# A change to a kernel

A Trainium2 kernel in raw Bass. Each change is traced through the code before it is run; then its result is given, and at the end why.

## The inputs

From the reference program:

~~~python
kernel_name = 'mk_metaformer_d2_conv_nchw128_r2_4f5443'
~~~

The reference program's inputs, by name, type and shape:

~~~text
x: float32 [16, 64, 36, 100]
L0_conv_w_d: float32 [64, 64, 1, 9]
L0_conv_w_u: float32 [64, 64, 1, 9]
L0_conv_w_r: float32 [64, 64, 9, 1]
L0_conv_w_l: float32 [64, 64, 9, 1]
L0_ffn_gate_w: float32 [32, 64]
L0_ffn_gate_b: float32 [32]
L0_ffn_weight1: float32 [32, 65, 256]
L0_ffn_weight2: float32 [32, 257, 64]
L1_conv_w_d: float32 [64, 64, 1, 9]
L1_conv_w_u: float32 [64, 64, 1, 9]
L1_conv_w_r: float32 [64, 64, 9, 1]
L1_conv_w_l: float32 [64, 64, 9, 1]
L1_ffn_W: float32 [64, 64]
L1_ffn_V: float32 [64, 64]
L1_ffn_gamma: float32 [64]
L1_ffn_beta: float32 [64]
~~~

## The kernel

This version passes the check below. Parts that the changes do not touch are left out, as marked.

~~~python
import concourse.bass as bass
from concourse import mybir
from contextlib import ExitStack
B, C, H, W = 16, 64, 36, 100
HB = B // 2
S = H * W
HP, WP = H // 2, W // 2
SLOT = S // 2
HALF = (HB + 1) * SLOT
KT = 9
OFFS = (0, -2, -1, 1, 2)
NO = len(OFFS)
CH_ROWS = 4
CH = CH_ROWS * W
NCH = H // CH_ROWS
RING = 3
E, D1, HID, D2, TOPK = 32, C + 1, 256, 257, 8
NG = 4
TC = 120
NTC = S // TC
EDGE = 2
SPLIT_TAPS = 2 * 2 * NO * 128
SPLIT_LINES = 4 * HB * (WP + 2 * EDGE)
SEG = 30
BODY = 4
EPS_C, EPS_T, EPS_BN = 1e-6, 1e-5, 1e-5
GONE = -3e38
def metaformer(nc, x, conv_w, gate_w, gate_b, weight1, weight2, rnn_w, rnn_v, gamma, beta, out, t_dram, x1_dram, x2_dram):
    fp32 = mybir.dt.float32
    ALU = mybir.AluOpType
    ACT = mybir.ActivationFunctionType
    ds = bass.ds
    with ExitStack() as ctx:
        def sb(name, shape):
            return ctx.enter_context(nc.sbuf_tensor(name, shape, fp32))
        def sem(name):
            return ctx.enter_context(nc.semaphore(name))
        img = sb("img", [128, 2 * HALF])
        with nc.sbuf_tensor("split", [128, SPLIT_TAPS + SPLIT_LINES], mybir.dt.float32r) as split:
            pass
        xl = sb("xl", [128, 2 * S])
        ring = sb("ring", [128, RING * CH])
        sums = sb("sums", [128, RING * CH])
        sq = sb("sq", [128, 2 * CH])
        rstd = sb("rstd", [128, CH])
        pick = sb("pick", [128, 254])
        spread = sb("spread", [128, 5 * 128])
# ... lines 48 to 61 left out
        wbd = sb("wbd", [128, 128])
        gb = sb("gb", [64, 2])
        bns = sb("bns", [128, NG * 2 * NCH * 6])
# ... lines 65 to 69 left out
        PS = [ctx.enter_context(nc.psum_tensor(f"ps{i}", [128, 512], fp32)) for i in range(8)]
        def half(buf, h):
            return buf[h * 64:(h + 1) * 64]
# ... lines 73 to 86 left out
        def line_pairs(h, part, d=0):
            return split_line(h, part)[:, :, EDGE + d:EDGE + d + WP]
# ... lines 89 to 93 left out
        def w2_at(c, e):
            return slots[:, 1, 1 + 2 * (2 * c + e // 16), (e % 16) * C:(e % 16 + 1) * C]
# ... lines 96 to 118 left out
        ln = [Norm(f"ln{i}") for i in range(4)]
# ... lines 120 to 130 left out
        ew_dma, hid_mm, hid_act, eo_mm, outt_ready, lh_zero, lh_tr, lh_ready, lhg_ready = (
            sem(n) for n in ("ew_dma", "hid_mm", "hid_act", "eo_mm", "outt_ready", "lh_zero", "lh_tr", "lh_ready", "lhg_ready"))
# ... lines 133 to 139 left out
        STEPS = [H - 1, H - 2, W - 1, W - 2]
        LINES0 = [1, H, 2 * H - 1, 2 * H + W - 2]
        STEPS0 = [0, H - 1, 2 * H - 3, 2 * H + W - 4]
        LINES = 2 * H + 2 * W - 4
        assert LINES == LINES0[3] + STEPS[3]
        def nat(t):
            v = t if len(t.shape) == 3 else t.rearrange("b c h w -> b c (h w)")
            return v.rearrange("(h b) c t -> h c b t", h=2)
        def nat_all(t):
            return t.rearrange("b c t -> c b t")
        def rows_view(p, h):
            return img[p[0]:p[1], h * HALF:(h + 1) * HALF].rearrange("p (b r j) -> p b r j", r=H, j=WP)
        def cols_view(p, h):
            return img[p[0]:p[1], h * HALF:(h + 1) * HALF].rearrange("p (b r j) -> p b r j", r=W, j=HP)
        LOW, HIGH, ALL = (0, 64), (64, 128), (0, 128)
        SIDE = (LOW, HIGH)
# ... lines 156 to 168 left out
        SRC = [nat(x), nat(x), nat(t_dram), nat(x1_dram)]
        DST = [None, nat(t_dram), nat(x1_dram), nat(x2_dram)]
        EPS = [EPS_C, EPS_T, EPS_C, EPS_T]
        N2 = 2 * NCH
        PER = N2 // RING
        def unit(i, g, v):
            return 2 * g + v if i != 2 else g * -2 + (HB - 1 - v)
        def stat_rows(n):
            return n % 4, 2 * (n // 4)
        def token_pieces(k):
            a, b = k * CH, (k + 1) * CH
            if b <= SLOT:
                return [(0, 0, a, CH)]
            if a >= SLOT:
                return [(0, 1, a - SLOT, CH)]
            return [(0, 0, a, SLOT - a), (SLOT - a, 1, 0, b - SLOT)]
        def slot_tokens(z, b, a, m):
            return slots[:, z, ds(b, 1), a:a + m].rearrange("p b t -> p (b t)")
        def whole(b):
            return slots[:, :, ds(b, 1), :].rearrange("p z b t -> p z (b t)")
        spare = slots[:, :, HB, :]
        def own(eng):
            eng.sem_inc(passed, 1)
        NIT = S // (BODY * SEG)
        HIT = NIT // 2
        block = ctx.enter_context(nc.Block())
        def sp_norm(sp, i, meanwhile=None):
            st = ln[i]
            def turn(g, meanwhile=None):
                units = [sp.snap(unit(i, g, v)) if not isinstance(g, int) else unit(i, g, v) for v in range(2)]
                def chunk(t, n):
                    v, k = n // NCH, n % NCH
                    return t[:, :, ds(units[v], 1), k * CH:(k + 1) * CH].rearrange("h c b t -> h c (b t)")
                def place(buf, n):
                    r = n % RING
                    return buf[:, r * CH:(r + 1) * CH]
                for n in range(RING):
                    sp.dma_start(place(ring, n), chunk(SRC[i], n)).then_inc(st.loaded[n % RING], 16)
                for n in range(N2):
                    if DST[i] is None:
                        sp.wait_ge(st.centred, g * N2 + (n + 1))
                        own(sp)
                    else:
                        sp.wait_ge(st.summed, g * N2 + (n + 1))
                        sp.dma_start(chunk(DST[i], n), place(sums, n)).then_inc(st.stored[n % RING], 16)
                    m = n + RING
                    if m < N2:
                        sp.dma_start(place(ring, m), chunk(SRC[i], m)).then_inc(st.loaded[m % RING], 16)
                if meanwhile:
                    meanwhile()
                if DST[i] is not None:
                    for r in range(RING):
                        sp.wait_ge(st.stored[r], 16 * (g * PER + PER))
                own(sp)
            with sp.Fori(0, NG if meanwhile is None else NG - 1) as g:
                turn(g)
            if meanwhile:
                turn(NG - 1, meanwhile)
        def load_w1(sp, part):
            z, b = [(0, 1), (0, 3), (0, 5), (0, 7), (0, 8)][part]
            e0 = 7 * part
            n = min(7, E - e0)
            sp.dma_start(slots[0:D1, z, b, 0:n * HID].rearrange("p (e h) -> p e h", e=n),
                         weight1[e0:e0 + n].rearrange("e d h -> d e h")).then_inc(ew_dma, 16)
        def load_w2(sp, part):
            c, e0 = part // 2, 16 * (part % 2)
            sp.dma_start(slots[:, 1, 1 + 2 * part, 0:16 * C].rearrange("p (e o) -> p e o", e=16),
                         weight2[e0:e0 + 16, c * 128:(c + 1) * 128, :].rearrange("e p o -> p e o")).then_inc(ew_dma, 16)
        def early_weights(sp):
            sp.wait_ge(ln[1].copied, 2 * NG)
            for part in range(1, 4):
                load_w1(sp, part)
                load_w2(sp, part)
            sp.wait_ge(prob_ready, 2 * NG)
            load_w1(sp, 0)
            load_w2(sp, 0)
# ... lines 245 to 319 left out
        def pe_taps(pe, l):
            pe.wait_ge(wdma[l], 64)
            wk = wraw.rearrange("p (a i k) -> p a k i", a=2, k=KT)
            for a in range(2):
                for k in range(KT):
                    if a == 1 and k % 4 == 0:
                        pe.wait_ge(wcp[l], k // 4 + 1)
                    last = pe.transpose(PS[4 + k // 4][0:64, (k % 4) * 128:(k % 4 + 1) * 128], wk[:, a, k, :], ident[:, :])
                    if k % 4 == 3 or k == KT - 1:
                        last.then_inc(wtr[l], 1)
        def pe_norm(pe, i, before=None, after=None, ending=None):
            st = ln[i]
            source = sums if DST[i] is not None else ring
            with pe.Fori(0, NG) as g:
                for n in range(N2 + 2):
                    if n < N2:
                        r = n % RING
                        if before:
                            for m in ((0, 1) if n == 0 else (n + 1,)):
                                if m < N2:
                                    before(g, m)
                        if i == 0:
                            pe.wait_ge(st.loaded[r], 16 * (g * PER + (n // RING + 1)))
                        else:
                            pe.wait_ge(st.summed, g * N2 + (n + 1))
                        if n >= RING:
                            pe.wait_ge(st.kept, g * N2 + (n - RING + 1))
                        pe.matmul(PS[r][:, 0:CH], centre[:, :], source[:, r * CH:(r + 1) * CH], start=True, stop=True
                                  ).then_inc(st.centred, 1)
                    if n >= 2:
                        m = n - 2
                        q, p = stat_rows(m)
                        c0 = 126 - 32 * q - p
                        pe.wait_ge(st.squared, g * N2 + (m + 1))
                        pe.matmul(PS[3][:, 0:CH], pick[:, c0:c0 + 128], sq[:, (m % 2) * CH:(m % 2 + 1) * CH],
                                  start=(m == 0), stop=(m == N2 - 1)).then_inc(st.var, 1)
                pe.wait_ge(st.rstd, g + 1)
                for n in range(N2 + 2):
                    if n < N2:
                        q, p = stat_rows(n)
                        if n >= RING:
                            pe.wait_ge(st.normed, g * N2 + (n - RING + 1))
                        pe.matmul(PS[n % RING][:, 0:CH], spread[32 * q:32 * q + 32, p * 64:p * 64 + 128],
                                  rstd[32 * q:32 * q + 32, :], start=True, stop=True).then_inc(st.spread, 1)
                    if n >= 2 and after:
                        after(g, n - 2)
                pe.wait_ge(st.normed, g * N2 + N2)
                if ending:
                    ending(g)
                own(pe)
        def pe_rows(pe, l, k):
            def step(s, banks):
                for h in range(2):
                    acc = banks[h][:, 0:HB * WP].rearrange("p (b j) -> p b j", b=HB)
                    def products(tap_part, line_part):
                        for d in OFFS:
                            t0 = (k * NO + d + 2) * 128
                            ins = pe.matmul(acc, taps_part[tap_part][:, t0:t0 + 128], line_pairs(h, line_part, d),
                                            start=(tap_part == line_part == 0 and d == OFFS[0]),
                                            stop=(line_part == 1 and d == OFFS[-1]))
                        return ins
                    pe.wait_ge(hi[l][h], s + LINES0[k])
                    products(0, 0)
                    products(1, 0)
                    pe.wait_ge(lo[l][h], s + LINES0[k])
                    products(0, 1).then_inc(conv[l][h], 1)
            each_step(pe, k, step)
        def pe_columns(pe, l, k):
            view, s0, src, _, pairs = shape_of(k)
            with pe.Fori(0, STEPS[k]) as s:
                at = pe.snap(src(s))
                for h in range(2):
                    acc = PS[h][:, 0:HB * pairs].rearrange("p (b j) -> p b j", b=HB)
                    v = view(ALL, h)
                    pe.wait_ge(state[l][h], s + LINES0[k])
                    for n, d in enumerate(OFFS):
                        lo, hi = max(0, -d), min(pairs, pairs - d)
                        last = pe.matmul(acc[:, :, lo:hi], taps[:, (k * NO + d + 2) * 128:(k * NO + d + 3) * 128],
                                         v[:, s0:s0 + HB, ds(at, 1), lo + d:hi + d].rearrange("p b r j -> p b (r j)"),
                                         start=(n == 0), stop=(n == NO - 1))
                    last.then_inc(conv[l][h], 1)
        def pe_layer(pe, l):
            pe.wait_ge(taps_lo[l], 1)
            pe_rows(pe, l, 0)
            pe_rows(pe, l, 1)
            pe_columns(pe, l, 2)
            pe_columns(pe, l, 3)
        def logits(pe, g, n):
            if n < NCH:
                return
            k = n - NCH
            if k >= 2:
                pe.wait_ge(ln[1].taken, g * NCH + (k - 1))
            pe.wait_ge(ln[1].normed, g * N2 + (n + 1))
            for v in range(2):
                last = pe.matmul(PS[5 + k % 2][:, 0:CH], gate[:, v * 128:(v + 1) * 128],
                                 xl[:, v * S + k * CH:v * S + (k + 1) * CH], start=(v == 0), stop=(v == 1))
            last.then_inc(ln[1].mixed, 1)
        def pooling(pe, g):
            for c in range(NTC + 1):
                if c in (0, NTC // 2):
                    pe.wait_ge(prob_ready, g * 2 + (c // (NTC // 2) + 1))
                    own(pe)
                if c < NTC:
                    bank = PS[5 + c % 2]
                    if c >= 2:
                        pe.wait_ge(tt_ready[c % 2], g * (NTC // 2) + c // 2)
                    pe.transpose(bank[0:TC, 0:128], slots[:, c // (NTC // 2), HB, (c % (NTC // 2)) * TC:(c % (NTC // 2) + 1) * TC], ident[:, :])
                    for v in range(2):
                        last = pe.transpose(bank[0:TC, 128 + v * 128:256 + v * 128],
                                            xl[:, v * S + c * TC:v * S + (c + 1) * TC], ident[:, :])
                    last.then_inc(transposed, 1)
                if c >= 1:
                    m = c - 1
                    pe.wait_ge(tt_ready[m % 2], g * (NTC // 2) + (m // 2 + 1))
                    o = (m % 2) * 384
                    for v in range(2):
                        last = pe.matmul(PS[v][:, 0:64], tt[:, o + 128 + v * 128:o + 256 + v * 128],
                                         tt[:, o + v * 64:o + (v + 1) * 64], start=(m == 0), stop=(m == NTC - 1))
                    last.then_inc(pool_mm, 1)
            pe.wait_ge(pool_read, g + 1)
        def mixture(pe, g, n):
            v, k = n // NCH, n % NCH
            if n == 0:
                pe.wait_ge(lhg_ready, g + 1)
            if n >= 2:
                pe.wait_ge(ln[2].summed, g * N2 + (n - 1))
            for o, z, a, m in token_pieces(k):
                last = pe.matmul(PS[5 + n % 2][:, o:o + m], lhg[:, (1 - v) * 128:(2 - v) * 128],
                                 slot_tokens(z, (HB - 2) - 2 * g, a, m), start=True, stop=True)
            last.then_inc(ln[2].mixed, 1)
        def rnn_input(pe, g, n):
            v, k = n // NCH, n % NCH
            if n >= 2:
                pe.wait_ge(ln[3].taken, g * N2 + (n - 1))
            pe.wait_ge(ln[3].normed, g * N2 + (n + 1))
            for o, z, a, m in token_pieces(k):
                last = pe.matmul(PS[5 + n % 2][:, o:o + m], wbd[:, :], slot_tokens(z, 2 * g + v, a, m), start=True, stop=True)
            last.then_inc(ln[3].mixed, 1)
        def fill_input(pe, bank, h, z, t0, s, c0, w, first):
            acc = PS[bank][0:64, 0:SEG * B].rearrange("p (t b) -> p b t", b=B)
            images = img[:, :].rearrange("p (z n) -> p z n", z=2)[:, ds(z, 1), s * SEG:s * SEG + HB * SLOT]
            tok = images.rearrange("p z (b t) -> p (z b) t", b=HB)[:, :, ds(t0 + c0, w)]
            pe.matmul(acc[:, h * HB:(h + 1) * HB, c0:c0 + w], wsc[h], tok, start=first, stop=True, skip_group_check=True)
        @block.tensor
        def _(pe):
# ... lines 466 to 481 left out
            pe_norm(pe, 1, after=lambda g, n: logits(pe, g, n), ending=lambda g: pooling(pe, g))
# ... lines 483 to 505 left out
            pe_norm(pe, 2, before=lambda g, n: mixture(pe, g, n))
            pe_layer(pe, 1)
            pe.wait_ge(rnn_w_ready, 1)
            pe_norm(pe, 3, after=lambda g, n: rnn_input(pe, g, n))
            pe.wait_ge(bn_dve, 1)
            pe.matmul(PS[7][:, 0:1], fold[:, :], bnm[:, 0:1], start=True, stop=True).then_inc(bn_pe, 1)
            pe.wait_ge(bn_dve, 2)
            pe.matmul(PS[7][:, 2:3], fold[:, :], bnm[:, 3:4], start=True, stop=True).then_inc(bn_pe, 1)
            pe.wait_ge(bn_dve, 3)
            pe.transpose(PS[7][0:64, 64:128], wrow, ident[0:64, 0:64])
# ... lines 516 to 545 left out
        def act_relayout(act, l):
            relayout(act, l, 1, lambda o, a: act.activation(o, a, ACT.Copy))
        def relayout(eng, l, h, move):
            eng.wait_ge(state[l][h], LINES0[2] - 1)
            eng.wait_ge(lo[l][h], LINES0[2] - 1)
            eng.sem_inc(relaid[l][h], 1)
            with eng.Fori(0, HB) as b:
                eng.wait_ge(relaid[l][h], b + 1)
                own(eng)
                for hp in range(2):
                    for wp in range(2):
                        dst = cols_view(SIDE[hp], h)[:, ds(b, 1), wp::2, :].rearrange("p b w j -> p (b w) j")
                        src = rows_view(SIDE[wp], h)[:, ds(b + 1, 1), hp::2, :].rearrange("p b r j -> p j (b r)")
                        last = move(dst, src)
                last.then_inc(relaid[l][h], 1)
            eng.wait_ge(relaid[l][h], HB + 1)
            eng.sem_inc(state[l][h], 1)
        def act_norm(act, i, copy=False, ending=None):
            st = ln[i]
            ahead = copy and not ending
            def natural(g, v, piece):
                h, hp = piece // 2, piece % 2
                dst = half(xl, h)[:, v * S:(v + 1) * S].rearrange("p (r w) -> p r w", w=W)[:, hp::2, :]
                src = cols_view(SIDE[hp], h)[:, ds(unit(i, g, v), 1), :, :].rearrange("p b w j -> p j (b w)")
                ins = act.activation(dst, src, ACT.Copy)
                if piece == 3:
                    ins.then_inc(st.copied, 1)
            def first_pair(g):
                for piece in range(4):
                    natural(g, 0, piece)
            def turn(g, final=False):
                if copy and not ahead:
                    first_pair(g)
                for n in range(N2):
                    act.wait_ge(st.kept, g * N2 + (n + 1))
                    if n >= 2:
                        act.wait_ge(st.var, g * N2 + (n - 1))
                    act.activation(sq[:, (n % 2) * CH:(n % 2 + 1) * CH], xl[:, n * CH:(n + 1) * CH], ACT.Square
                                   ).then_inc(st.squared, 1)
                    if copy and n in (1, 3, 5, 7):
                        natural(g, 1, n // 2)
                act.wait_ge(st.var, g * N2 + N2)
                act.activation(rstd[:, :], PS[3][:, 0:CH], ACT.Sqrt, bias=eps[:, i:i + 1]).then_inc(st.std, 1)
                if ending:
                    ending(g)
                elif copy:
                    if not final:
                        act.wait_ge(st.normed, g * N2 + NCH)
                        own(act)
                        first_pair(g + 1)
                    act.wait_ge(st.normed, g * N2 + N2)
                    own(act)
            if ahead:
                first_pair(0)
                with act.Fori(0, NG - 1) as g:
                    turn(g)
                turn(NG - 1, final=True)
            else:
                with act.Fori(0, NG) as g:
                    turn(g)
        def take_logits(act, g, k):
            act.wait_ge(ln[1].mixed, g * NCH + (k + 1))
            for o, z, a, m in token_pieces(k):
                last = act.activation(spare[:, z, a:a + m], PS[5 + k % 2][:, o:o + m], ACT.Identity, bias=gbias[:, 0:1])
            last.then_inc(ln[1].taken, 1)
        def route(act, g):
            for k in range(NCH):
# ... lines 613 to 628 left out
        def sums_stored(eng, g):
            for r in range(RING):
                eng.wait_ge(ln[1].stored[r], 16 * (g * PER + PER))
            own(eng)
        def take_transposed(eng, g, c, move):
            eng.wait_ge(transposed, g * NTC + (c + 1))
            if c >= 2:
                eng.wait_ge(pool_mm, g * NTC + (c - 1))
            move(tt[:, (c % 2) * 384:(c % 2 + 1) * 384], PS[5 + c % 2][0:TC, 0:384]).then_inc(tt_ready[c % 2], 1)
        @block.scalar
        def _(act):
# ... lines 640 to 655 left out
            act_norm(act, 3, copy=True)
# ... lines 657 to 669 left out
        def dve_taps(dve, l):
            for a in range(2):
                for j, (k0, k1) in enumerate(((0, 4), (4, 8), (8, 9))):
                    dve.wait_ge(wtr[l], a * 3 + j + 1)
                    dve.tensor_copy(wt[:, a, k0:k1, :, :],
                                    PS[4 + j][0:64, 0:(k1 - k0) * 128].rearrange("p (k s o) -> p k s o", s=2, o=64)
                                    ).then_inc(wcp[l], 1)
            dve.wait_ge(wcp[l], 6)
            for q in range(4):
                for ip in range(2):
                    for op in range(2):
                        d0, d1 = (-2, 2) if ip == op else (-1, 2) if ip < op else (-2, 1)
                        k0 = 2 * d0 + 4 + ip - op
                        dst = half(taps, ip)[:, q * NO * 128:(q + 1) * NO * 128].rearrange("p (d o c) -> p d o c", d=NO, o=2)
                        last = dve.tensor_copy(dst[:, d0 + 2:d1 + 3, op, :], wt[:, q // 2, k0:k0 + 2 * (d1 - d0) + 1:2, q % 2, :])
            last.then_inc(taps_ready[l], 1)
            dve.wait_ge(taps_ready[l], 1)
        def dve_norm(dve, i, later=None, ending=None):
            st = ln[i]
            with dve.Fori(0, NG) as g:
                units = [dve.snap(unit(i, g, v) + 1) for v in range(2)]
                for n in range(N2 + 1):
                    if n < N2 and i > 0:
                        v, k, r = n // NCH, n % NCH, n % RING
                        rc = ring[:, r * CH:(r + 1) * CH]
                        dve.wait_ge(st.loaded[r], 16 * (g * PER + (n // RING + 1)))
                        if n >= RING:
                            dve.wait_ge(st.stored[r], 16 * (g * PER + n // RING))
                        if i == 2:
                            dve.wait_ge(st.mixed, g * N2 + (n + 1))
                            add = PS[5 + n % 2][:, 0:CH]
                        else:
                            dve.wait_ge(st.copied, g * 2 + (v + 1))
                            add = xl[:, v * S + k * CH:v * S + (k + 1) * CH]
                        dve.tensor_tensor(sums[:, r * CH:(r + 1) * CH], add, rc, ALU.add).then_inc(st.summed, 1)
                    if n >= 1:
                        m = n - 1
                        dve.wait_ge(st.centred, g * N2 + (m + 1))
                        dve.tensor_copy(xl[:, m * CH:(m + 1) * CH], PS[m % RING][:, 0:CH]).then_inc(st.kept, 1)
                dve.wait_ge(st.std, g + 1)
                dve.reciprocal(rstd[:, :], rstd[:, :]).then_inc(st.rstd, 1)
                for n in range(N2 + 2):
                    if n < N2:
                        v, k = n // NCH, n % NCH
                        xc, rs = xl[:, n * CH:(n + 1) * CH], PS[n % RING][:, 0:CH]
                        dve.wait_ge(st.spread, g * N2 + (n + 1))
                        if i in (0, 2):
                            for h in range(2):
                                for wp in range(2):
                                    dst = rows_view(SIDE[wp], h)[:, ds(units[v], 1), k * CH_ROWS:(k + 1) * CH_ROWS, :]
                                    parity = (lambda t: half(t, h).rearrange("p (r j e) -> p r j e", j=WP, e=2)[:, :, :, wp])
                                    last = dve.tensor_tensor(dst.rearrange("p b r j -> p (b r) j"), parity(xc), parity(rs), ALU.mult)
                        elif i == 1:
                            last = dve.tensor_tensor(xc, xc, rs, ALU.mult)
                        else:
                            for o, z, a, c in token_pieces(k):
                                last = dve.tensor_tensor(slot_tokens(z, 2 * g + v, a, c), xc[:, o:o + c], rs[:, o:o + c], ALU.mult)
                        last.then_inc(st.normed, 1)
                    if n >= 2 and later:
                        later(g, n - 2)
                if ending:
                    ending(g)
        def dve_route(dve, g):
            dve.wait_ge(ln[1].taken, g * NCH + NCH)
            own(dve)
            dve.max(top8[:, :], spare).then_inc(top_max, 1)
            dve.wait_ge(top_max, g + 1)
            dve.tensor_scalar(stat[:, 0:1], top8[:, 0:1], -1.0, None, ALU.mult).then_inc(top_found, 1)
            other = slots[:, :, 1, :]
            dve.match_replace(other, top8[:, :], spare, GONE).then_inc(replaced, 1)
# ... lines 740 to 747 left out
            def scale(z):
                dve.wait_ge(kept_top, g * 2 + (z + 1))
                if z == 0:
                    dve.wait_ge(inverse, g + 1)
                own(dve)
                dve.tensor_scalar(spare[:, z], spare[:, z], stat[:, 2:3], None, ALU.mult).then_inc(prob_ready, 1)
# ... lines 754 to 769 left out
            def step(s, banks):
                at = target(s) if isinstance(s, int) else dve.snap(target(s))
                for h in range(2):
                    acc = banks[h][:, 0:HB * WP].rearrange("p (b j) -> p b j", b=HB)
                    line = rows_view(ALL, h)[:, 1:1 + HB, ds(at, 1), :].rearrange("p b r j -> p b (r j)")
                    dve.wait_ge(conv[l][h], s + (STEPS0[k] + 1))
                    own(dve)
                    dve.scalar_tensor_tensor(out=line_pairs(h, 0), in0=acc, scalar=0.0, in1=line, op0=ALU.max, op1=ALU.add
                                             ).then_inc(hi[l][h], 1)
                    dve.scalar_tensor_tensor(out=line, in0=acc, scalar=0.0, in1=line, op0=ALU.max, op1=ALU.add
                                             ).then_inc(state[l][h], 1)
                    split_low(dve, l, h, line, s + (LINES0[k] + 1))
            each_step(dve, k, step)
        def dve_columns(dve, l, k):
            view, s0, _, target, pairs = shape_of(k)
            with dve.Fori(0, STEPS[k]) as s:
                at = dve.snap(target(s))
                for h in range(2):
                    acc = PS[h][:, 0:HB * pairs].rearrange("p (b j) -> p b j", b=HB)
                    line = view(ALL, h)[:, s0:s0 + HB, ds(at, 1), :].rearrange("p b r j -> p b (r j)")
                    dve.wait_ge(conv[l][h], s + (STEPS0[k] + 1))
                    dve.scalar_tensor_tensor(out=line, in0=acc, scalar=0.0, in1=line, op0=ALU.max, op1=ALU.add
                                             ).then_inc(state[l][h], 1)
# ... lines 793 to 811 left out
        def bn_take(dve, g, n):
            dve.wait_ge(ln[3].mixed, g * N2 + (n + 1))
            dve.bn_stats(bns[:, ds(g * (N2 * 6) + n * 6, 6)], PS[5 + n % 2][:, 0:CH]).then_inc(ln[3].taken, 1)
        @block.vector
        def _(dve):
# ... lines 817 to 845 left out
            dve_norm(dve, 3, later=lambda g, n: bn_take(dve, g, n))
            def link(ins, n):
                ins.then_inc(bn_step, 1)
                dve.wait_ge(bn_step, n)
            dve.wait_ge(ln[3].taken, NG * N2)
            dve.bn_aggr(bnm[:, 0:2], bns[:, :]).then_inc(bn_dve, 1)
            dve.wait_ge(bn_pe, 1)
            link(dve.tensor_tensor(bnm[:, 2:3], bnm[:, 0:1], PS[7][:, 0:1], ALU.subtract), 1)
# ... lines 854 to 878 left out
_INS = ['x', 'L0_conv_w_d', 'L0_conv_w_u', 'L0_conv_w_r', 'L0_conv_w_l', 'L0_ffn_gate_w', 'L0_ffn_gate_b', 'L0_ffn_weight1',
        'L0_ffn_weight2', 'L1_conv_w_d', 'L1_conv_w_u', 'L1_conv_w_r', 'L1_conv_w_l', 'L1_ffn_W', 'L1_ffn_V', 'L1_ffn_gamma',
        'L1_ffn_beta']
_OUTS = [((B, C, H, W), 'float32')]
def kernel(**inputs):
# ... lines 884 to 889 left out
    for name in _INS:
        v = _np.ascontiguousarray(inputs[name])
        arrays[f"in_{name}_dram"] = v
        a[name] = nc.dram_tensor(f"in_{name}_dram", v.shape, _mybir.dt.from_np(v.dtype), kind="ExternalInput").ap()
    outs = [nc.dram_tensor(f"out_{i}_dram", shape, _mybir.dt.from_np(_np.dtype(dtype)), kind="ExternalOutput").ap()
            for i, (shape, dtype) in enumerate(_OUTS)]
    scratch = [nc.dram_tensor(f"{n}_dram", (B, C, S), _mybir.dt.float32, kind="Internal").ap() for n in ("t", "x1", "x2")]
# ... lines 897 to 902 left out
~~~

## The check

Each version is built for the chip and then run in the instruction-level simulator with its race detector on. The run must end, and the outputs must be finite and agree with the reference within bounds. A version can fail by a data race, a semaphore race, a deadlock, NaN or inf, wrong values, a read of memory that it has not written, or a refusal by the build. The simulator fills memory that was never written with NaN and refuses most reads of bytes that still belong to an earlier tile.

## Change 1, to the kernel above

~~~diff
--- before.py
+++ after.py
@@ -137,6 +137,7 @@
         passed = sem("passed")
         step_mm, step_y, seg_done, x2_in, added, out_st = (
             sem(n) for n in ("step_mm", "step_y", "seg_done", "x2_in", "added", "out_st"))
+        SPREAD = (PS[4], PS[7])
         STEPS = [H - 1, H - 2, W - 1, W - 2]
         LINES0 = [1, H, 2 * H - 1, 2 * H + W - 2]
         STEPS0 = [0, H - 1, 2 * H - 3, 2 * H + W - 4]
@@ -170,9 +171,32 @@
         DST = [None, nat(t_dram), nat(x1_dram), nat(x2_dram)]
         EPS = [EPS_C, EPS_T, EPS_C, EPS_T]
         N2 = 2 * NCH
-        PER = N2 // RING
-        def unit(i, g, v):
-            return 2 * g + v if i != 2 else g * -2 + (HB - 1 - v)
+        def index(u, k):
+            g, d, v = u
+            return g * N2 + (d * N2 + v * NCH + k)
+        def ring_use(u, k):
+            g, d, v = u
+            return g * (N2 // RING) + (d * N2 + v * NCH + k) // RING
+        def units_before(u):
+            g, d, v = u
+            return g * 2 + (2 * d + v)
+        def batch(i, u):
+            g, d, v = u
+            return g * 2 + (2 * d + v) if i != 2 else g * -2 + (HB - 1 - 2 * d - v)
+        def pipeline(eng, i, phase, ending=None):
+            if i == 1:
+                with eng.Fori(0, NG) as g:
+                    phase(None, (g, 0, 0))
+                    phase((g, 0, 0), (g, 0, 1))
+                    phase((g, 0, 1), None)
+                    ending(g)
+            else:
+                phase(None, (0, 0, 0))
+                with eng.Fori(0, NG - 1) as g:
+                    phase((g, 0, 0), (g, 0, 1))
+                    phase((g, 0, 1), (g, 1, 0))
+                phase((NG - 1, 0, 0), (NG - 1, 0, 1))
+                phase((NG - 1, 0, 1), None)
         def stat_rows(n):
             return n % 4, 2 * (n // 4)
         def token_pieces(k):
@@ -194,36 +218,34 @@
         block = ctx.enter_context(nc.Block())
         def sp_norm(sp, i, meanwhile=None):
             st = ln[i]
-            def turn(g, meanwhile=None):
-                units = [sp.snap(unit(i, g, v)) if not isinstance(g, int) else unit(i, g, v) for v in range(2)]
+            def turn(g, final=False):
+                at = [batch(i, (g, v // 2, v % 2)) for v in range(2 if final else 3)]
+                if not final:
+                    at = [sp.snap(b) for b in at]
                 def chunk(t, n):
                     v, k = n // NCH, n % NCH
-                    return t[:, :, ds(units[v], 1), k * CH:(k + 1) * CH].rearrange("h c b t -> h c (b t)")
-                def place(buf, n):
+                    return t[:, :, ds(at[v], 1), k * CH:(k + 1) * CH].rearrange("h c b t -> h c (b t)")
+                for n in range(N2):
                     r = n % RING
-                    return buf[:, r * CH:(r + 1) * CH]
-                for n in range(RING):
-                    sp.dma_start(place(ring, n), chunk(SRC[i], n)).then_inc(st.loaded[n % RING], 16)
-                for n in range(N2):
                     if DST[i] is None:
                         sp.wait_ge(st.centred, g * N2 + (n + 1))
                         own(sp)
                     else:
                         sp.wait_ge(st.summed, g * N2 + (n + 1))
-                        sp.dma_start(chunk(DST[i], n), place(sums, n)).then_inc(st.stored[n % RING], 16)
-                    m = n + RING
-                    if m < N2:
-                        sp.dma_start(place(ring, m), chunk(SRC[i], m)).then_inc(st.loaded[m % RING], 16)
-                if meanwhile:
-                    meanwhile()
-                if DST[i] is not None:
-                    for r in range(RING):
-                        sp.wait_ge(st.stored[r], 16 * (g * PER + PER))
-                own(sp)
-            with sp.Fori(0, NG if meanwhile is None else NG - 1) as g:
+                        sp.dma_start(chunk(DST[i], n), sums[:, r * CH:(r + 1) * CH]).then_inc(st.stored[r], 16)
+                    if not final or n + RING < N2:
+                        sp.dma_start(ring[:, r * CH:(r + 1) * CH], chunk(SRC[i], n + RING)).then_inc(st.loaded[r], 16)
+            for r in range(RING):
+                sp.dma_start(ring[:, r * CH:(r + 1) * CH],
+                             SRC[i][:, :, batch(i, (0, 0, 0)), r * CH:(r + 1) * CH]).then_inc(st.loaded[r], 16)
+            with sp.Fori(0, NG - 1) as g:
                 turn(g)
+            turn(NG - 1, final=True)
             if meanwhile:
-                turn(NG - 1, meanwhile)
+                meanwhile()
+            if DST[i] is not None:
+                for r in range(RING):
+                    sp.wait_ge(st.stored[r], 16 * NG * (N2 // RING))
         def load_w1(sp, part):
             z, b = [(0, 1), (0, 3), (0, 5), (0, 7), (0, 8)][part]
             e0 = 7 * part
@@ -235,7 +257,7 @@
             sp.dma_start(slots[:, 1, 1 + 2 * part, 0:16 * C].rearrange("p (e o) -> p e o", e=16),
                          weight2[e0:e0 + 16, c * 128:(c + 1) * 128, :].rearrange("e p o -> p e o")).then_inc(ew_dma, 16)
         def early_weights(sp):
-            sp.wait_ge(ln[1].copied, 2 * NG)
+            sp.wait_ge(ln[1].copied, NG * N2)
             for part in range(1, 4):
                 load_w1(sp, part)
                 load_w2(sp, part)
@@ -330,43 +352,43 @@
         def pe_norm(pe, i, before=None, after=None, ending=None):
             st = ln[i]
             source = sums if DST[i] is not None else ring
-            with pe.Fori(0, NG) as g:
-                for n in range(N2 + 2):
-                    if n < N2:
+            def phase(b, a):
+                for n in range(NCH + 2):
+                    if a and n < NCH:
                         r = n % RING
                         if before:
                             for m in ((0, 1) if n == 0 else (n + 1,)):
-                                if m < N2:
-                                    before(g, m)
+                                if m < NCH:
+                                    before(a, m)
                         if i == 0:
-                            pe.wait_ge(st.loaded[r], 16 * (g * PER + (n // RING + 1)))
+                            pe.wait_ge(st.loaded[r], (ring_use(a, n) + 1) * 16)
                         else:
-                            pe.wait_ge(st.summed, g * N2 + (n + 1))
+                            pe.wait_ge(st.summed, index(a, n + 1))
                         if n >= RING:
-                            pe.wait_ge(st.kept, g * N2 + (n - RING + 1))
+                            pe.wait_ge(st.kept, index(a, n - RING + 1))
                         pe.matmul(PS[r][:, 0:CH], centre[:, :], source[:, r * CH:(r + 1) * CH], start=True, stop=True
                                   ).then_inc(st.centred, 1)
-                    if n >= 2:
+                    if b and n < NCH:
+                        if n == 0:
+                            pe.wait_ge(st.rstd, units_before(b) + 1)
+                        q, p = stat_rows(n)
+                        if n >= 2:
+                            pe.wait_ge(st.normed, index(b, n - 1))
+                        pe.matmul(SPREAD[n % 2][:, 0:CH], spread[32 * q:32 * q + 32, p * 64:p * 64 + 128],
+                                  rstd[32 * q:32 * q + 32, :], start=True, stop=True).then_inc(st.spread, 1)
+                    if a and n >= 2:
                         m = n - 2
                         q, p = stat_rows(m)
                         c0 = 126 - 32 * q - p
-                        pe.wait_ge(st.squared, g * N2 + (m + 1))
-                        pe.matmul(PS[3][:, 0:CH], pick[:, c0:c0 + 128], sq[:, (m % 2) * CH:(m % 2 + 1) * CH],
-                                  start=(m == 0), stop=(m == N2 - 1)).then_inc(st.var, 1)
-                pe.wait_ge(st.rstd, g + 1)
-                for n in range(N2 + 2):
-                    if n < N2:
-                        q, p = stat_rows(n)
-                        if n >= RING:
-                            pe.wait_ge(st.normed, g * N2 + (n - RING + 1))
-                        pe.matmul(PS[n % RING][:, 0:CH], spread[32 * q:32 * q + 32, p * 64:p * 64 + 128],
-                                  rstd[32 * q:32 * q + 32, :], start=True, stop=True).then_inc(st.spread, 1)
-                    if n >= 2 and after:
-                        after(g, n - 2)
-                pe.wait_ge(st.normed, g * N2 + N2)
-                if ending:
-                    ending(g)
-                own(pe)
+                        j = (a[2] * NCH + m) % 2
+                        pe.wait_ge(st.squared, index(a, m + 1))
+                        if m == 0 and b:
+                            pe.wait_ge(st.std, units_before(b) + 1)
+                        pe.matmul(PS[3][:, 0:CH], pick[:, c0:c0 + 128], sq[:, j * CH:(j + 1) * CH],
+                                  start=(m == 0), stop=(m == NCH - 1)).then_inc(st.var, 1)
+                    if b and n >= 2 and after:
+                        after(b, n - 2)
+            pipeline(pe, i, phase, ending)
         def pe_rows(pe, l, k):
             def step(s, banks):
                 for h in range(2):
@@ -404,13 +426,13 @@
             pe_rows(pe, l, 1)
             pe_columns(pe, l, 2)
             pe_columns(pe, l, 3)
-        def logits(pe, g, n):
-            if n < NCH:
+        def logits(pe, u, k):
+            g, _, v = u
+            if v == 0:
                 return
-            k = n - NCH
             if k >= 2:
                 pe.wait_ge(ln[1].taken, g * NCH + (k - 1))
-            pe.wait_ge(ln[1].normed, g * N2 + (n + 1))
+            pe.wait_ge(ln[1].normed, index(u, k + 1))
             for v in range(2):
                 last = pe.matmul(PS[5 + k % 2][:, 0:CH], gate[:, v * 128:(v + 1) * 128],
                                  xl[:, v * S + k * CH:v * S + (k + 1) * CH], start=(v == 0), stop=(v == 1))
@@ -438,23 +460,25 @@
                                          tt[:, o + v * 64:o + (v + 1) * 64], start=(m == 0), stop=(m == NTC - 1))
                     last.then_inc(pool_mm, 1)
             pe.wait_ge(pool_read, g + 1)
-        def mixture(pe, g, n):
-            v, k = n // NCH, n % NCH
+        def mixture(pe, u, k):
+            g, d, v = u
+            n = v * NCH + k
             if n == 0:
-                pe.wait_ge(lhg_ready, g + 1)
+                pe.wait_ge(lhg_ready, g + (d + 1))
             if n >= 2:
-                pe.wait_ge(ln[2].summed, g * N2 + (n - 1))
+                pe.wait_ge(ln[2].summed, index(u, k - 1))
             for o, z, a, m in token_pieces(k):
                 last = pe.matmul(PS[5 + n % 2][:, o:o + m], lhg[:, (1 - v) * 128:(2 - v) * 128],
-                                 slot_tokens(z, (HB - 2) - 2 * g, a, m), start=True, stop=True)
+                                 slot_tokens(z, g * -2 + (HB - 2 - 2 * d), a, m), start=True, stop=True)
             last.then_inc(ln[2].mixed, 1)
-        def rnn_input(pe, g, n):
-            v, k = n // NCH, n % NCH
-            if n >= 2:
-                pe.wait_ge(ln[3].taken, g * N2 + (n - 1))
-            pe.wait_ge(ln[3].normed, g * N2 + (n + 1))
+        def rnn_input(pe, u, k):
+            g, _, v = u
+            n = v * NCH + k
+            if k >= 2:
+                pe.wait_ge(ln[3].taken, index(u, k - 1))
+            pe.wait_ge(ln[3].normed, index(u, k + 1))
             for o, z, a, m in token_pieces(k):
-                last = pe.matmul(PS[5 + n % 2][:, o:o + m], wbd[:, :], slot_tokens(z, 2 * g + v, a, m), start=True, stop=True)
+                last = pe.matmul(PS[5 + k % 2][:, o:o + m], wbd[:, :], slot_tokens(z, g * 2 + v, a, m), start=True, stop=True)
             last.then_inc(ln[3].mixed, 1)
         def fill_input(pe, bank, h, z, t0, s, c0, w, first):
             acc = PS[bank][0:64, 0:SEG * B].rearrange("p (t b) -> p b t", b=B)
@@ -479,7 +503,7 @@
             pe_norm(pe, 0)
             pe_layer(pe, 0)
             pe.wait_ge(gate_ready, 1)
-            pe_norm(pe, 1, after=lambda g, n: logits(pe, g, n), ending=lambda g: pooling(pe, g))
+            pe_norm(pe, 1, after=lambda u, k: logits(pe, u, k), ending=lambda g: pooling(pe, g))
             pe.wait_ge(ew_dma, 16 * 11)
             pv = pooled[:, :].rearrange("p (b e) -> p e b", e=E)
             for e in range(E):
@@ -503,10 +527,10 @@
             last.then_inc(lh_tr, 1)
             pe_taps(pe, 1)
             pe.wait_ge(wcp[1], 6)
-            pe_norm(pe, 2, before=lambda g, n: mixture(pe, g, n))
+            pe_norm(pe, 2, before=lambda u, k: mixture(pe, u, k))
             pe_layer(pe, 1)
             pe.wait_ge(rnn_w_ready, 1)
-            pe_norm(pe, 3, after=lambda g, n: rnn_input(pe, g, n))
+            pe_norm(pe, 3, after=lambda u, k: rnn_input(pe, u, k))
             pe.wait_ge(bn_dve, 1)
             pe.matmul(PS[7][:, 0:1], fold[:, :], bnm[:, 0:1], start=True, stop=True).then_inc(bn_pe, 1)
             pe.wait_ge(bn_dve, 2)
@@ -562,47 +586,36 @@
             eng.sem_inc(state[l][h], 1)
         def act_norm(act, i, copy=False, ending=None):
             st = ln[i]
-            ahead = copy and not ending
-            def natural(g, v, piece):
-                h, hp = piece // 2, piece % 2
-                dst = half(xl, h)[:, v * S:(v + 1) * S].rearrange("p (r w) -> p r w", w=W)[:, hp::2, :]
-                src = cols_view(SIDE[hp], h)[:, ds(unit(i, g, v), 1), :, :].rearrange("p b w j -> p j (b w)")
-                ins = act.activation(dst, src, ACT.Copy)
-                if piece == 3:
-                    ins.then_inc(st.copied, 1)
-            def first_pair(g):
-                for piece in range(4):
-                    natural(g, 0, piece)
-            def turn(g, final=False):
-                if copy and not ahead:
-                    first_pair(g)
-                for n in range(N2):
-                    act.wait_ge(st.kept, g * N2 + (n + 1))
-                    if n >= 2:
-                        act.wait_ge(st.var, g * N2 + (n - 1))
-                    act.activation(sq[:, (n % 2) * CH:(n % 2 + 1) * CH], xl[:, n * CH:(n + 1) * CH], ACT.Square
-                                   ).then_inc(st.squared, 1)
-                    if copy and n in (1, 3, 5, 7):
-                        natural(g, 1, n // 2)
-                act.wait_ge(st.var, g * N2 + N2)
+            def natural(u, k):
+                r = k % RING
+                if k >= RING or i == 3 and (u[1] or u[2] or not isinstance(u[0], int)) or i == 1 and u[2]:
+                    act.wait_ge(st.stored[r], ring_use(u, k) * 16)
+                    own(act)
+                for h in range(2):
+                    for hp in range(2):
+                        dst = half(sums, h)[:, r * CH:(r + 1) * CH].rearrange("p (r w) -> p r w", w=W)[:, hp::2, :]
+                        src = cols_view(SIDE[hp], h)[:, ds(batch(i, u), 1), :, k * (CH_ROWS // 2):(k + 1) * (CH_ROWS // 2)]
+                        last = act.activation(dst, src.rearrange("p b w j -> p j (b w)"), ACT.Copy)
+                last.then_inc(st.copied, 1)
+            def phase(b, a):
+                if not a:
+                    return
+                for n in range(NCH + 1):
+                    if copy and n < NCH:
+                        natural(a, n)
+                    if n >= 1:
+                        m = n - 1
+                        j = (a[2] * NCH + m) % 2
+                        act.wait_ge(st.kept, index(a, m + 1))
+                        if m >= 2:
+                            act.wait_ge(st.var, index(a, m - 1))
+                        act.activation(sq[:, j * CH:(j + 1) * CH], xl[:, a[2] * S + m * CH:a[2] * S + (m + 1) * CH], ACT.Square
+                                       ).then_inc(st.squared, 1)
+                if b:
+                    act.wait_ge(st.spread, index(b, NCH))
+                act.wait_ge(st.var, index(a, NCH))
                 act.activation(rstd[:, :], PS[3][:, 0:CH], ACT.Sqrt, bias=eps[:, i:i + 1]).then_inc(st.std, 1)
-                if ending:
-                    ending(g)
-                elif copy:
-                    if not final:
-                        act.wait_ge(st.normed, g * N2 + NCH)
-                        own(act)
-                        first_pair(g + 1)
-                    act.wait_ge(st.normed, g * N2 + N2)
-                    own(act)
-            if ahead:
-                first_pair(0)
-                with act.Fori(0, NG - 1) as g:
-                    turn(g)
-                turn(NG - 1, final=True)
-            else:
-                with act.Fori(0, NG) as g:
-                    turn(g)
+            pipeline(act, i, phase, ending)
         def take_logits(act, g, k):
             act.wait_ge(ln[1].mixed, g * NCH + (k + 1))
             for o, z, a, m in token_pieces(k):
@@ -628,7 +641,7 @@
             own(act)
         def sums_stored(eng, g):
             for r in range(RING):
-                eng.wait_ge(ln[1].stored[r], 16 * (g * PER + PER))
+                eng.wait_ge(ln[1].stored[r], g * (16 * N2 // RING) + 16 * N2 // RING)
             own(eng)
         def take_transposed(eng, g, c, move):
             eng.wait_ge(transposed, g * NTC + (c + 1))
@@ -686,49 +699,58 @@
             dve.wait_ge(taps_ready[l], 1)
         def dve_norm(dve, i, later=None, ending=None):
             st = ln[i]
-            with dve.Fori(0, NG) as g:
-                units = [dve.snap(unit(i, g, v) + 1) for v in range(2)]
-                for n in range(N2 + 1):
-                    if n < N2 and i > 0:
-                        v, k, r = n // NCH, n % NCH, n % RING
-                        rc = ring[:, r * CH:(r + 1) * CH]
-                        dve.wait_ge(st.loaded[r], 16 * (g * PER + (n // RING + 1)))
-                        if n >= RING:
-                            dve.wait_ge(st.stored[r], 16 * (g * PER + n // RING))
-                        if i == 2:
-                            dve.wait_ge(st.mixed, g * N2 + (n + 1))
-                            add = PS[5 + n % 2][:, 0:CH]
-                        else:
-                            dve.wait_ge(st.copied, g * 2 + (v + 1))
-                            add = xl[:, v * S + k * CH:v * S + (k + 1) * CH]
-                        dve.tensor_tensor(sums[:, r * CH:(r + 1) * CH], add, rc, ALU.add).then_inc(st.summed, 1)
-                    if n >= 1:
-                        m = n - 1
-                        dve.wait_ge(st.centred, g * N2 + (m + 1))
-                        dve.tensor_copy(xl[:, m * CH:(m + 1) * CH], PS[m % RING][:, 0:CH]).then_inc(st.kept, 1)
-                dve.wait_ge(st.std, g + 1)
-                dve.reciprocal(rstd[:, :], rstd[:, :]).then_inc(st.rstd, 1)
-                for n in range(N2 + 2):
-                    if n < N2:
-                        v, k = n // NCH, n % NCH
-                        xc, rs = xl[:, n * CH:(n + 1) * CH], PS[n % RING][:, 0:CH]
-                        dve.wait_ge(st.spread, g * N2 + (n + 1))
-                        if i in (0, 2):
-                            for h in range(2):
-                                for wp in range(2):
-                                    dst = rows_view(SIDE[wp], h)[:, ds(units[v], 1), k * CH_ROWS:(k + 1) * CH_ROWS, :]
-                                    parity = (lambda t: half(t, h).rearrange("p (r j e) -> p r j e", j=WP, e=2)[:, :, :, wp])
-                                    last = dve.tensor_tensor(dst.rearrange("p b r j -> p (b r) j"), parity(xc), parity(rs), ALU.mult)
-                        elif i == 1:
-                            last = dve.tensor_tensor(xc, xc, rs, ALU.mult)
-                        else:
-                            for o, z, a, c in token_pieces(k):
-                                last = dve.tensor_tensor(slot_tokens(z, 2 * g + v, a, c), xc[:, o:o + c], rs[:, o:o + c], ALU.mult)
-                        last.then_inc(st.normed, 1)
-                    if n >= 2 and later:
-                        later(g, n - 2)
-                if ending:
-                    ending(g)
+            def total(u, k):
+                r = k % RING
+                dve.wait_ge(st.loaded[r], (ring_use(u, k) + 1) * 16)
+                if i == 2:
+                    if k >= RING or u[1] or u[2]:
+                        dve.wait_ge(st.stored[r], ring_use(u, k) * 16)
+                    dve.wait_ge(st.mixed, index(u, k + 1))
+                    add = PS[5 + (u[2] * NCH + k) % 2][:, 0:CH]
+                else:
+                    dve.wait_ge(st.copied, index(u, k + 1))
+                    add = sums[:, r * CH:(r + 1) * CH]
+                dve.tensor_tensor(sums[:, r * CH:(r + 1) * CH], add, ring[:, r * CH:(r + 1) * CH], ALU.add).then_inc(st.summed, 1)
+            def keep(u, k):
+                c0 = u[2] * S + k * CH
+                dve.wait_ge(st.centred, index(u, k + 1))
+                dve.tensor_copy(xl[:, c0:c0 + CH], PS[k % RING][:, 0:CH]).then_inc(st.kept, 1)
+            def scale(u, k, at):
+                c0 = u[2] * S + k * CH
+                xc, rs = xl[:, c0:c0 + CH], SPREAD[k % 2][:, 0:CH]
+                dve.wait_ge(st.spread, index(u, k + 1))
+                if i in (0, 2):
+                    for h in range(2):
+                        for wp in range(2):
+                            dst = rows_view(SIDE[wp], h)[:, ds(at, 1), k * CH_ROWS:(k + 1) * CH_ROWS, :]
+                            parity = (lambda t: half(t, h).rearrange("p (r j e) -> p r j e", j=WP, e=2)[:, :, :, wp])
+                            last = dve.tensor_tensor(dst.rearrange("p b r j -> p (b r) j"), parity(xc), parity(rs), ALU.mult)
+                elif i == 1:
+                    last = dve.tensor_tensor(xc, xc, rs, ALU.mult)
+                else:
+                    for o, z, a, c in token_pieces(k):
+                        last = dve.tensor_tensor(slot_tokens(z, batch(i, u), a, c), xc[:, o:o + c], rs[:, o:o + c], ALU.mult)
+                last.then_inc(st.normed, 1)
+            def phase(b, a):
+                if b and i in (0, 2):
+                    at = batch(i, b) + 1
+                    if not isinstance(b[0], int):
+                        at = dve.snap(at)
+                else:
+                    at = None
+                for n in range(NCH + 3):
+                    if a and n < NCH and i > 0:
+                        total(a, n)
+                    if a and 1 <= n <= NCH:
+                        keep(a, n - 1)
+                    if b and 1 <= n <= NCH:
+                        scale(b, n - 1, at)
+                    if b and n >= 3 and later:
+                        later(b, n - 3)
+                if a:
+                    dve.wait_ge(st.std, units_before(a) + 1)
+                    dve.reciprocal(rstd[:, :], rstd[:, :]).then_inc(st.rstd, 1)
+            pipeline(dve, i, phase, ending)
         def dve_route(dve, g):
             dve.wait_ge(ln[1].taken, g * NCH + NCH)
             own(dve)
@@ -809,9 +831,10 @@
             relayout(dve, l, 0, lambda o, a: dve.tensor_copy(o, a))
             dve_columns(dve, l, 2)
             dve_columns(dve, l, 3)
-        def bn_take(dve, g, n):
-            dve.wait_ge(ln[3].mixed, g * N2 + (n + 1))
-            dve.bn_stats(bns[:, ds(g * (N2 * 6) + n * 6, 6)], PS[5 + n % 2][:, 0:CH]).then_inc(ln[3].taken, 1)
+        def bn_take(dve, u, k):
+            g, _, v = u
+            dve.wait_ge(ln[3].mixed, index(u, k + 1))
+            dve.bn_stats(bns[:, ds(g * (N2 * 6) + (v * NCH + k) * 6, 6)], PS[5 + k % 2][:, 0:CH]).then_inc(ln[3].taken, 1)
         @block.vector
         def _(dve):
             dve.wait_ge(consts, 1)
@@ -843,7 +866,7 @@
             dve_taps(dve, 1)
             dve_norm(dve, 2)
             dve_layer(dve, 1)
-            dve_norm(dve, 3, later=lambda g, n: bn_take(dve, g, n))
+            dve_norm(dve, 3, later=lambda u, k: bn_take(dve, u, k))
             def link(ins, n):
                 ins.then_inc(bn_step, 1)
                 dve.wait_ge(bn_step, n)
~~~

### Trace

1. Hunks in order.
- `SPREAD = (PS[4], PS[7])`: new banks for the spread matmuls.
- `index`, `ring_use`, `units_before`, `batch`, `pipeline`: a unit is (g, d, v), one image slot of NCH = 9 chunks, and phases overlap unit b's scaling with unit a's centring.
- `sp_norm`: ring loads run across turns, and `stored` is waited for only at the end.
- `early_weights`: `copied` target becomes NG*N2.
- `pe_norm`: banks 0-2 centre, bank 3 variance, banks 4 and 7 spread.
- `logits`, `mixture`, `rnn_input`: per-unit counts on banks 5 and 6.
- `act_norm`: natural-order copies now go to `sums`, 9 per unit, not to `xl`.
- `sums_stored`: same target, rewritten.
- `dve_norm`: `total`, `keep`, `scale`, with an in-place add in `sums`. `bn_take`: per-unit counts.

2. Counts. N2 = 18, RING = 3. `index((g,0,1),k)` = 18g+9+k, and `index((g,1,0),k)` = 18g+18+k. `ring_use((g,0,1),k)` = 6g+(9+k)//3. Since 9 divides by 3, slot k%3 agrees with n%3 throughout. The final `stored` target is 16*4*6 = 384, and each slot gets 24 stores of 16 = 384. `copied` is 9 per unit over 8 units = 72 = NG*N2. `sums_stored`: 96g+96, equal to the old 16*(6g+6). All agree.

3. SP loads. Turn g handles 18 chunks and prefetches n+3, up to n = 20, whose `v` is 2; `at` has three entries unless final, where `n + RING < N2` stops it. For i = 2 the third entry is (g,1,0), giving -2g+5, which is the next turn's first batch (7-2(g+1)). Ring reuse follows `summed`, or `centred` for i = 0, which is when its last reader has finished. Closed.

4. Is bank PS[0] free when unit a's chunk 0 is centred? There is no `kept` wait for n < 3. Where PE's previous phase had a unit a, it ended on `squared, index(a, 9)`, and ACT squares chunk 8 only after `kept` reaches 9. So banks 0-2 have been drained there.

5. Spread banks. For n >= 2, `st.normed, index(b, n - 1)` covers chunk n-2 on the same bank. For n = 0 and 1 the previous unit's chunks 8 and 7 are readers; PE waits `st.rstd, units_before(b) + 1`, raised by a reciprocal that DVE issues after those scales. The Trainium skill states that the VectorE queue is strict FIFO, so this order holds. PS[4] also serves `pe_taps`, but norm 2 follows `wcp[1] >= 6`. In norm 0 the spread needs DVE's reciprocal, and PE's taps themselves wait for DVE's copies; the order of the DVE block there is left out.

6. PS[3] and `rstd`. The first variance matmul of a waits for `std` of b, so ACT has read PS[3]. ACT overwrites `rstd` only after `spread, index(b, NCH)`, so PE's reads of it are finished. With b None in norm 1, g >= 1, ACT's `route` waits on `mixed`, which follows `normed` 9 of the second unit, hence every spread. `sq`: index j reuses a buffer after `var, index(a, m - 1)`, and across units after `var, index(a, NCH)`. Closed.

7. Does the loop lock? At n, PE centres a,n, then spreads b,n, which needs scale n-2. DVE does that scale at its n-1, after total n-1 and keep n-2, both served by PE iterations up to n-1. In norm 2, `mixture(a, n+1)` needs `summed` n, i.e. totals up to n-1, and total n needs mixed n, issued one iteration earlier. ACT's natural n comes before square n-1 and needs no later kept. No cycle.

8. `xl` halves. keep writes half a[2] while scale reads half b[2]; consecutive units alternate. In norm 3 natural reads slot `batch(a)` while scale writes slot `batch(b)` = a-1, disjoint. In norm 2, scale of (0,0,0) writes slot 8 and the mixture reads slot 6; (1,0,0) writes slot 6 while slot 4 is read. Disjoint as well.

9. `sums` within a norm. For k >= 3 natural waits for `stored[r]`. PE also reads `sums`; before natural n, ACT has waited for `kept` n-1, so centre n-3 is done. DVE's in-place add waits for `copied`, and SP's store for `summed`. Both operands of that add start at partition 0, legal for DVE. bn and rnn banks: chunk 0 of the next unit follows `rstd`, raised after `bn_take` of chunk 8. Good.

10. Is ACT's first write to `sums` in norm 1, g >= 1, ordered? The stores are covered if ACT's ending calls `sums_stored`. If `tt` shares bytes with `sums`, PE's last `pool_mm` reads must also be over; `take_transposed` for c = 29 guarantees `pool_mm` only up to g*30+28. Where `tt` lies, and which engine reads the pooled banks, are in left-out lines. This remains open.

11. Same question for norm 3's unit (0,0,0), k < 3: natural waits for no `stored`. The last three stores of norm 2 read `sums`; SP waits for them at the end of its norm. Formerly DVE's write to `sums` followed `loaded` of norm 3, issued after that wait. ACT now writes before any `loaded` wait. A whole conv layer lies between in time, over 250 steps, and `act_relayout` waits on DVE state only. ACT's block lines between the norms are left out, so an ordering edge is neither shown nor excluded. In simulated time the stores are long finished.

12. `early_weights`: `copied >= 72` means the last column slots have been read before slots 3, 5 and 7 are overwritten. DVE consumes `sums`, not those slots, so this holds.

13. Weighing. Counts, banks, ring and phase order all close in the printed lines. The riskiest new access is ACT's write into `sums`: inside a unit `act.wait_ge(st.stored[r], ring_use(u, k) * 16)` closes it, while at the start of norm 3 and at each turn of norm 1 it rests on left-out lines. If something fails, a data race there comes first. The forecast is a pass, with clear doubt on that point.

Verdict before the run: it passes the check (chance of passing: 60 in 100).

### Result

The version failed with a data race.

~~~text
RaceCondition: Single-core race (core 0)
WRITE(sums) without proper synchronization with prior op READ(sums) that updates ln2_stored0 to 384, but this WRITE only waited on ln2_stored0 >= 368. The prior op is SDMA packets on HWDGE queue of SP (qSPDynamicHW) engines 0,1 (#385 on engine 0).
Prior Instruction I-803 :  SP DMACopy wait:S[ln2_summed]>=70 out=[dt.float32@x1_dram_set+2400:[[1843200, 2], [3600, 64], [1, 400]]] in=[dt.float32@sums_set:[[1200, 128], [1, 1], [1, 400]]] queue=qSPDynamicHW mode=Copy oob_is_err=True cce_op=AluOpType.bypass single_packet=False ant_dge_precooked=False  update:S[ln2_stored0]+=16
Current Instruction I-6080 : ACT Activation wait:S[state1_1]>=268 out=[dt.float32@sums_set:[[1200, 64], [200, 2], [1, 100]]] in=[dt.float32@img_set:[[32400, 64], [1, 2], [18, 100]], 0, 1, 0] func=ActivationFunctionType.Copy 
~~~

## Trying a fix

Step 11 found it: I-803 is norm 2's store of chunk 69 from `sums`, raising `ln2_stored0` to 384. I-6080, norm 3's first ACT copy, has only 368 covered, 23 stores of 24. Each first-use slot needs norm 2's final count awaited on ACT itself.

~~~diff
--- before.py
+++ after.py
@@ -592,4 +592,7 @@
                     act.wait_ge(st.stored[r], ring_use(u, k) * 16)
                     own(act)
+                elif i == 3:
+                    act.wait_ge(ln[2].stored[r], 16 * NG * (N2 // RING))
+                    own(act)
                 for h in range(2):
                     for hp in range(2):
~~~

The new branch is reached only by unit (0,0,0), chunks 0 to 2, and waits for 16 * 4 * 6 = 384 on each slot, the full total. Norm 2's stores need nothing from norm 3, so no deadlock arises. Norm 1's first copies ran earlier without a report. The remaining doubt is the end of norm 3, where ACT no longer waits for `normed` before left-out lines. Chance of passing: 80 in 100.

The patched version passed the check.

The patched version passed, which confirms the missing edge from norm 2's last stores to ACT's first writes. It was not run on a chip. The patch cures the fault: the wait counts every store of each slot. The count need not be awaited on ACT itself, as the text before the run has it: an ACT wait on an increment that SP makes after its final `stored` waits would order the copies as well. It gives up only a possible overlap of norm 3's first two copies with those stores. The printed lines show no other place to mend; norm 1's first copies rest on left-out lines.

## Why change 1 failed

The rule is the checker's, from the message: a compute engine's write to bytes that a DMA reads must be ordered, on a chain that reaches the writing engine, after that DMA's completion. The Trainium skill's DMA page agrees that only the full count shows a DMA complete.

Before the change, `natural` wrote `xl`, and DVE made the first write to `sums` after `st.loaded`, whose DMAs followed SP's wait.

On a chip the pair is equally unordered, but a whole conv layer lies between; whether bytes would be lost is not run and unclear.

The trace in hindsight. Step 11 stood on the fault and let it go. It leaned on "In simulated time the stores are long finished", but the check has a race detector, and distance in time is not an ordering edge.

The printed code allowed more. The layer's progress in the printed lines runs through `conv`, `hi`, `lo` and `state`, and none of these depends on the last `stored` increments. The highest norm 2 `stored` wait in `total` is one store short. Change 1 adds no wait to the `@block.scalar` body, and the old ACT code had no write to `sums` in norm 3 to protect. Step 13 then ranked this race first among possible failures but still forecast a pass at 60.

Step 10 left norm 1's turns open. The patched version adds nothing there, and its run met no race. The ring and store counts of steps 2 and 3 hold on recount.

To carry over. When a change gives a buffer a new first writer on another engine, trace a semaphore wait from the previous phase's last DMA read of that buffer to the new writer. Elapsed time, or a wait held only by the issuing engine, does not order them for the race detector.
